# A change to a kernel

A Trainium2 kernel in raw Bass. Each change is traced through the code before it is run; then its result is given, and at the end why.

## The inputs

From the reference program:

~~~python
kernel_name = 'mk_xattn_ffn_d2_seqx_r8_64a6a6'
~~~

The reference program's inputs, by name, type and shape:

~~~text
x: float32 [4, 512, 128]
ctx_1024: float32 [4, 32, 128]
mask_BxS2_bf1: bool [4, 32]
L0_xattn_Wq: float32 [128, 128]
L0_xattn_bq: float32 [128]
L0_xattn_Wk: float32 [128, 128]
L0_xattn_bk: float32 [128]
L0_xattn_Wv: float32 [128, 128]
L0_xattn_bv: float32 [128]
L0_xattn_Wo: float32 [128, 128]
L0_xattn_bo: float32 [128]
L0_ffn_router_w: float32 [8, 128]
L0_ffn_w1: float32 [8, 128, 512]
L0_ffn_w2: float32 [8, 512, 128]
L1_xattn_Wq: float32 [128, 128]
L1_xattn_bq: float32 [128]
L1_xattn_Wk: float32 [128, 128]
L1_xattn_bk: float32 [128]
L1_xattn_Wv: float32 [128, 128]
L1_xattn_bv: float32 [128]
L1_xattn_Wo: float32 [128, 128]
L1_xattn_bo: float32 [128]
L1_ffn_router_w: float32 [128, 8]
L1_ffn_router_b: float32 [8]
L1_ffn_w1: float32 [8, 128, 1024]
L1_ffn_b1: float32 [8, 1024]
L1_ffn_w2: float32 [8, 512, 128]
L1_ffn_b2: float32 [8, 128]
~~~

## The kernel

This version passes the check below. Parts that the changes do not touch are left out, as marked.

~~~python
from contextlib import ExitStack
import numpy as np
import concourse.bass as bass
from concourse import mybir
from concourse.alu_op_type import AluOpType as ALU
ACT = mybir.ActivationFunctionType
F32 = mybir.dt.float32
F16 = mybir.dt.float16
BF16 = mybir.dt.bfloat16
I32 = mybir.dt.int32
U8 = mybir.dt.uint8
AX = mybir.AxisListType.X
P = 128
BATCH, SEQ, DIM = 4, 512, 128
KEYS, HEADS = 32, 16
HD = DIM // HEADS
TOKENS = BATCH * SEQ
TILES = TOKENS // P
GROUP = SEQ // P
GROUPS = TILES // GROUP
GW = GROUP * P
EXPERTS = 8
HID = 512
CH = HID // P
HK = HEADS * KEYS
HPC = P // KEYS
VW = HPC * (HD + 1)
BLOCK = 4
EPS = 1e-5
# ... lines 30 to 38 stand in the diff
    eng.wait_ge(sem, count + CREDIT)
def free(eng, sem, count):
# ... lines 41 to 61 stand in the diff
            if 0 <= step - lag < n:
                emit(step - lag)
def positive(eng, sem, count):
    if count > 0:
        eng.wait_ge(sem, count)
def build(nc, a, out):
    ctx = ExitStack()
    with ctx:
        def sb(name, shape, dt=F32):
            return ctx.enter_context(nc.sbuf_tensor(name, shape, dt))
        def sem(name):
            return ctx.enter_context(nc.semaphore(name))
        def cols(t, i, w=P):
            return t[:, bass.ds(i * w, w)]
        xn_dram = nc.dram_tensor("xn_rows", [TOKENS, DIM], F32, kind="Internal").ap()
        xx_dram = nc.dram_tensor("xn_x_rows", [TOKENS, 2 * DIM], F32, kind="Internal").ap()
        y_dram = nc.dram_tensor("expert_rows", [2 * TOKENS, DIM], F32, kind="Internal").ap()
        b1_dram = nc.dram_tensor("b1_parts", [3, EXPERTS * 2 * HID], BF16, kind="Internal").ap()
        b2_dram = nc.dram_tensor("b2_parts", [3, EXPERTS * DIM], BF16, kind="Internal").ap()
# ... lines 81 to 85 left out
        before = sb("before", [P, P], F16)
# ... lines 87 to 90 left out
        tile_no = sb("tile_no", [P, MAXT])
# ... lines 92 to 105 left out
        for L in range(2):
# ... lines 107 to 125 left out
        NB1, NB2 = EXPERTS * 2 * HID // P, EXPERTS * DIM // P
        bias_in = sb("bias_in", [P, NB1 + NB2])
        bias_left = sb("bias_left", [P, 2, NB1 + NB2])
        bias_parts = sb("bias_parts", [P, 3, NB1 + NB2], BF16)
        b1 = sb("b1", [3, EXPERTS * 2 * HID], BF16)
        b2 = sb("b2", [3, EXPERTS * DIM], BF16)
# ... lines 132 to 135 left out
        vareps, rstd, mr, nbias = (sb(n, [P, TILES]) for n in ("vareps", "rstd", "mr", "nbias"))
        vareps2, rstd2, mr2, nbias2 = (sb(n, [P, TILES]) for n in ("vareps2", "rstd2", "mr2", "nbias2"))
        xn = sb("xn", [P, 2 * GW])
# ... lines 139 to 159 left out
        cmp = sb("cmp", [P, EXPERTS * TILES])
        etile = sb("etile", [P, 4, EXPERTS])
        cmpj = sb("cmpj", [P, MAXT * EXPERTS])
        etabf = sb("etabf", [P, MAXT])
        etab = [sb("etab0", [P, MAXT], I32), sb("etab1", [P, MAXT], I32)]
        gate = [sb("gate0", [P, TILES]), sb("gate1", [P, TILES])]
        slotf = sb("slotf", [P, 2 * TILES])
        slot = [sb("slots_0", [P, 2 * TILES], I32), sb("slots_1", [P, 2 * TILES], I32)]
        slot_r = sb("slot_r", [P, 2 * TILES], I32)
        slot_j = sb("slot_j", [P, 2 * TILES], I32)
        rowf = sb("rowf", [P, 2 * TILES])
        colf = sb("colf", [P, 2 * TILES])
# ... lines 172 to 181 stand in the diff
        xkeep = sb("xkeep", [P, BLOCK * DIM])
        yout = xb
        psA = ctx.enter_context(nc.psum_tensor("psA", [P, 4 * 512], F32))
        psB = ctx.enter_context(nc.psum_tensor("psB", [P, 2 * 512], F32))
        psX = ctx.enter_context(nc.psum_tensor("psX", [P, 512], F32))
        psL = ctx.enter_context(nc.psum_tensor("psL", [P, 512], F32))
        def ps_scores(r):
            return psA[:, r * 512:r * 512 + HK]
        def ps_probsT(r):
            return psA[:, (2 + r) * 512:(2 + r) * 512 + HK]
# ... lines 192 to 198 stand in the diff
            "in_x0", "in_x1", "in_ctx", "in_w0", "in_w1", "in_b0", "in_small"))
        in_e0, in_e1, in_bias, parts_out, parts_in = map(sem, (
            "in_e0", "in_e1", "in_bias", "parts_out", "parts_in"))
        consts, zeroed = sem("consts"), sem("zeroed")
        ps_set, sb_set = sem("ps_set"), sem("sb_set")
        kT_ready, rep_ready = sem("kT_ready"), sem("rep_ready")
        mask_ready, kbd_ready = sem("mask_ready"), [sem("kbd0_ready"), sem("kbd1_ready")]
        vaug_ready = [sem("vaug0_ready"), sem("vaug1_ready")]
# ... lines 207 to 213 stand in the diff
        names = ["q_ps", "qT", "s_ps", "mx", "sh", "p", "pT_ps", "pT", "o_ps", "rs", "o", "oT_ps", "oT", "y_ps",
                 "x1", "xb", "stat2", "mv2", "veps2", "rstd2", "mr2", "nb2"]
        A = {n: sem(n) for n in names}
        landed = sem("landed")
        fnames = ["idx", "idx2", "keep", "T_ps", "xT", "h_ps", "act", "hid", "hT_ps", "hT", "y_ps", "y"]
# ... lines 219 to 225 stand in the diff
            "gpsimd": ("xb", "veps2", "rstd2", "mr2", "nb2"),
            "scalar": ("qT", "p", "pT", "oT"),
            "tensor": ("q_ps", "s_ps", "pT_ps", "o_ps", "oT_ps", "y_ps"),
            "vector": ("mx", "sh", "rs", "o", "x1", "stat2", "mv2"),
        }
        expert_makers = {
            "gpsimd": (("idx", "idx2"), ("idx", "idx2")), "tensor": (("T_ps", "h_ps", "hT_ps", "y_ps"),) * 2,
            "scalar": (("xT", "hid", "y"), ("xT", "act", "hT", "keep")), "vector": (("hT",), ("hid", "y")),
        }
        def give_credit(eng, name):
            for n in makers[name]:
                eng.sem_inc(A[n], CREDIT)
            for L in range(2):
                for n in expert_makers[name][L]:
                    eng.sem_inc(F[L][n], CREDIT)
        block = ctx.enter_context(nc.Block())
        @block.sync
        def _(sp):
            sp.sem_inc(landed, CREDIT)
            xr = a["x"].rearrange("b (t p) d -> p (b t) d", p=P)
            xv = x[:, :].rearrange("p (t d) -> p t d", d=DIM)
            sp.dma_start(ctx_sb[:, :], a["ctx_1024"].rearrange("b s d -> (b s) d")).then_inc(in_ctx, 16)
            sp.dma_start(xv[:, 0:GROUP, :], xr[:, 0:GROUP, :]).then_inc(in_x0, 16)
            for t, n in ((wk, "Wk"), (wv, "Wv"), (wq, "Wq"), (wo, "Wo")):
                sp.dma_start(t[0][:, :], a[f"L0_xattn_{n}"]).then_inc(in_w0, 16)
            sp.dma_start(xv[:, GROUP:, :], xr[:, GROUP:, :]).then_inc(in_x1, 16)
            for k, n in enumerate(("Wq", "Wk", "Wv", "Wo")):
                sp.dma_start(wload[:, k * DIM:(k + 1) * DIM], a[f"L1_xattn_{n}"]).then_inc(in_w1, 16)
            sp.dma_start(rw_in[:, :], a["L0_ffn_router_w"]).then_inc(in_w1, 16)
            sp.dma_start(bias_in[:, 0:NB1], a["L1_ffn_b1"].rearrange("e (q n) -> (e q) n", n=NB1)).then_inc(in_bias, 16)
            sp.dma_start(bias_in[:, NB1:], a["L1_ffn_b2"].rearrange("e (q n) -> (e q) n", n=NB2)).then_inc(in_bias, 16)
            for L, s_in in ((0, in_e0), (1, in_e1)):
                n1 = HID * (L + 1)
                sp.dma_start(w1[L][:, :].rearrange("p (e n) -> p e n", n=n1),
                             a[f"L{L}_ffn_w1"].rearrange("e c n -> c e n")).then_inc(s_in, 16)
                sp.dma_start(w2[L][:, :].rearrange("p (k d) -> p k d", d=DIM),
                             a[f"L{L}_ffn_w2"].rearrange("e (c p) d -> p (e c) d", p=P)).then_inc(s_in, 16)
# ... lines 263 to 290 stand in the diff
                pipelined(sp, SLOT_TILES[L], [(0, landed_rows)])
        @block.gpsimd
        def _(pool):
            give_credit(pool, "gpsimd")
# ... lines 295 to 298 left out
            pool.memset(carry[:, :], 1.0).then_inc(zeroed, 1)
            pool.memset(ones16[:, :], 1.0).then_inc(consts, 1)
            pool.memset(onesb[:, :], 1.0).then_inc(consts, 1)
            pool.memset(ones8[:, :], 1.0).then_inc(consts, 1)
# ... lines 303 to 308 stand in the diff
            for m, n, w in ((headmask, HEADS, HD), (groupmask, HPC, KEYS)):
                pool.affine_select(out=m[:, :], in_=m[:, :], compare_op=ALU.is_ge, fill=0.0, base=0,
                                   pattern=[[-w, n]], channel_multiplier=1).then_inc(zeroed, 1)
            pool.wait_ge(zeroed, 7)
            for m, n, w in ((headmask, HEADS, HD), (groupmask, HPC, KEYS)):
                pool.affine_select(out=m[:, :], in_=m[:, :], compare_op=ALU.is_ge, fill=0.0, base=w - 1,
                                   pattern=[[w, n]], channel_multiplier=-1).then_inc(consts, 1)
            pool.affine_select(out=before[:, :], in_=before[:, :], compare_op=ALU.is_gt, fill=0.0, base=0,
                               pattern=[[1, P]], channel_multiplier=-1).then_inc(consts, 1)
            pool.affine_select(out=carry[:, :], in_=carry[:, :], compare_op=ALU.not_equal, fill=0.0, base=0,
                               pattern=[[0, EXPERTS], [1, TILES]], channel_multiplier=0).then_inc(consts, 1)
            for t, pat, base, cm in (
                    (iota_row, [[1, P]], 0, 0), (iota_tiles, [[1, MAXT]], 0, 0), (tile_no, [[1, MAXT]], 0, 0),
                    (prefer, [[-1, EXPERTS]], EXPERTS, 0), (steps128, [[P, TILES]], 0, 0),
                    (token1[:, 0:TILES], [[P, TILES]], 1, 1), (token1[:, TILES:], [[-P, TILES]], -1, -1)):
                pool.iota(t[:, :], pat, base=base, channel_multiplier=cm,
                          allow_small_or_imprecise_dtypes=True).then_inc(consts, 1)
            def spread_keys(L, first):
                for b in range(first, BATCH):
                    pool.tensor_tensor(kbd[L][:, b * HK:(b + 1) * HK].rearrange("p (h k) -> p h k", h=HEADS),
                                       kT[L][:, b * KEYS:(b + 1) * KEYS].unsqueeze(1).to_broadcast([P, HEADS, KEYS]),
                                       headmask[:, :].unsqueeze(2).to_broadcast([P, HEADS, KEYS]),
                                       ALU.mult).then_inc(kbd_ready[L], 1)
            links = [0]
            def link(ins):
                links[0] += 1
                ins.then_inc(pchain, 1)
                pool.wait_ge(pchain, links[0])
            for L in range(2):
                D, N0 = A, L * TILES
                def norm_terms(g):
                    c = slice(g * GROUP, (g + 1) * GROUP)
                    m = mv[:, :].rearrange("p (t k) -> p k t", k=2)
                    pool.wait_ge(mv_ready, N0 + GROUP * (g + 1))
# ... lines 343 to 345 left out
                    pool.tensor_tensor(nbias[:, c], mr[:, c], minus_one[:, :].to_broadcast([P, GROUP]), ALU.mult
                                       ).then_inc(nb_ready, 1)
# ... lines 348 to 351 left out
                def norm_terms2(i, u, g):
# ... lines 353 to 361 left out
                    pool.tensor_tensor(rstd2[:, c], vareps2[:, c], minus_half[:, :].to_broadcast([P, GROUP]), ALU.pow
                                       ).then_inc(D["rstd2"], 1)
                    ready(pool, D["rstd2"], G0 + g + 1)
                    pool.tensor_tensor(mr2[:, c], m[:, 0, :], rstd2[:, c], ALU.mult).then_inc(D["mr2"], 1)
                    ready(pool, D["mr2"], G0 + g + 1)
                    pool.tensor_tensor(nbias2[:, c], mr2[:, c], minus_one[:, :].to_broadcast([P, GROUP]), ALU.mult
                                       ).then_inc(D["nb2"], 1)
# ... lines 369 to 373 left out
                pool.wait_ge(mv_ready, N0 + TILES)
# ... lines 375 to 377 left out
                if L == 0:
# ... lines 379 to 381 left out
                    pool.tensor_scalar(maskrow[0:1, :].rearrange("p (b h k) -> p b h k", b=BATCH, h=HEADS),
                                       maskf[0:1, :].rearrange("p (b k) -> p b k", b=BATCH).unsqueeze(2)
                                       .to_broadcast([1, BATCH, HEADS, KEYS]),
                                       -1.0, -FILL, ALU.add, ALU.mult).then_inc(mrow_ready, 1)
                NT = SLOT_TILES[L]
                pool.wait_ge(R[L]["index"], 1)
                for u in range(2):
                    pool.wait_ge(stored[u], 16 * 2 * (L + 1))
                if L == 1:
# ... lines 391 to 419 stand in the diff
        @block.scalar
        def _(act):
            def row(ap):
                return ap.rearrange("(a n) -> a n", a=1).partition_broadcast(P).rearrange("p a n -> p (a n)")
# ... lines 424 to 434 left out
            for L in range(2):
                D, N0 = A, L * TILES
                def normalise(n, rs, nb):
                    def emit(g):
                        if n % 2 == 0:
                            act.wait_ge(nb_ready, L * GROUPS + g + 1)
                        else:
                            ready(act, D["nb2"], L * GROUPS + g + 1)
# ... lines 443 to 453 stand in the diff
                        act.wait_ge(xT_ps, GROUPS * n + g + 1)
                        act.activation(xT[:, g * GW:(g + 1) * GW], ps_group[g % 2], ACT.Copy).then_inc(xT_ready, 1)
                    return emit
                def evac_q(i, u, g):
                    r = u % 2
                    ready(act, D["q_ps"], N0 + i + 1)
                    free(act, D["s_ps"], N0 + i - 1)
                    act.activation(qT[:, r * P:(r + 1) * P], ps_q, ACT.Identity, bias=bq[L][:, 0:1]).then_inc(D["qT"], 1)
                def exp(i, u, g):
                    r = u % 2
                    ready(act, D["sh"], N0 + i + 1)
                    free(act, D["pT_ps"], N0 + i - 1)
                    act.activation(probs[:, r * HK:(r + 1) * HK], shifted[:, r * HK:(r + 1) * HK], ACT.Exp,
                                   scale=SCALE).then_inc(D["p"], 1)
                def evac_p(i, u, g):
                    r = u % 2
                    ready(act, D["pT_ps"], N0 + i + 1)
                    free(act, D["o_ps"], N0 + i - 1)
                    act.activation(probsT[:, r * HK:(r + 1) * HK], ps_probsT(r), ACT.Copy
                                   ).then_inc(D["pT"], 1)
                def evac_o(i, u, g):
                    r = u % 2
                    ready(act, D["oT_ps"], N0 + i + 1)
                    free(act, D["y_ps"], N0 + i - 1)
                    act.activation(headsT[:, r * P:(r + 1) * P], ps_oT, ACT.Copy).then_inc(D["oT"], 1)
# ... lines 479 to 486 stand in the diff
                NT = SLOT_TILES[L]
                E = F[L]
                def gelu(j, u, g):
                    r = u % 2
                    ready(act, E["h_ps"], j + 1)
                    free(act, E["hT_ps"], j - 1)
                    act.activation(hid[:, r * HID:(r + 1) * HID], psA[:, r * 512:r * 512 + HID], ACT.Gelu
                                   ).then_inc(E["hid"], 1)
                def sigmoid(j, u, g):
                    r = u % 2
                    ready(act, E["h_ps"], j + 1)
                    free(act, E["hid"], j - 1)
                    act.activation(sig[:, r * HID:(r + 1) * HID], psA[:, (2 * r + 1) * 512:(2 * r + 2) * 512],
# ... lines 500 to 511 left out
                def keep_x(j, u, g):
                    act.wait_ge(gathered[L][u], 16 * (g + 1))
# ... lines 514 to 527 left out
        def _(dve):
            give_credit(dve, "vector")
            links = [0]
            def link(ins):
                links[0] += 1
                ins.then_inc(vchain, 1)
                dve.wait_ge(vchain, links[0])
            V = nc.vector
            evac = [0]
            def setup_evac(make):
                bank = setup_banks[evac[0] % 8]
                evac[0] += 1
                dve.wait_ge(ps_set, evac[0])
                make(bank).then_inc(sb_set, 1)
            def setup_keys_values(L):
                setup_evac(lambda ps: V.tensor_scalar(kT[L][:, :], ps, bk[L][:, 0:1], None, ALU.add))
                if L == 1:
                    dve.wait_ge(sb_set, evac[0])
                    dve.wait_ge(mask_ready, 1)
                    link(V.tensor_tensor(kT[1][:, :], kT[1][:, :], maskf[:, :], ALU.mult))
                    dve.sem_inc(kT_ready, 1)
                else:
                    dve.wait_ge(sb_set, evac[0])
                    dve.sem_inc(kT_ready, 1)
                    V.tensor_tensor(kbd[L][:, 0:HK].rearrange("p (h k) -> p h k", h=HEADS),
                                    kT[L][:, 0:KEYS].unsqueeze(1).to_broadcast([P, HEADS, KEYS]),
                                    headmask[:, :].unsqueeze(2).to_broadcast([P, HEADS, KEYS]),
                                    ALU.mult).then_inc(kbd_ready[L], 1)
                for b in range(BATCH):
                    setup_evac(lambda ps: V.tensor_tensor(vrows[:, b * DIM:(b + 1) * DIM], ps, bv[L][:, :], ALU.add))
                dve.wait_ge(sb_set, evac[0])
                va = vaug[L][:, :].rearrange("p (b h d) -> p b h d", b=BATCH, h=HEADS)
                for b in range(BATCH):
                    vc = va[:, b].rearrange("p (c h) d -> p c h d", c=CH)
                    vr = vrows[:, b * DIM:(b + 1) * DIM].rearrange("p (c h d) -> p c h d", c=CH, h=HPC)
                    V.tensor_tensor(vc[:, :, :, 0:HD], vr,
                                    groupmask[:, :].unsqueeze(1).unsqueeze(3).to_broadcast([P, CH, HPC, HD]),
                                    ALU.mult).then_inc(vaug_ready[L], 1)
                    V.tensor_copy(vc[:, :, :, HD], groupmask[:, :].unsqueeze(1).to_broadcast([P, CH, HPC])
                                  ).then_inc(vaug_ready[L], 1)
            def setup_layer1():
                dve.wait_ge(in_small, 16 * 7)
                for k, t in enumerate((wq, wk, wv, wo)):
                    setup_evac(lambda ps: V.tensor_copy(t[1][:, :], ps))
                setup_keys_values(1)
                dve.wait_ge(in_bias, 32)
                left = bias_in[:, :]
                for k in range(3):
                    link(V.tensor_copy(bias_parts[:, k, :], left))
                    if k < 2:
                        link(V.tensor_tensor(bias_left[:, k, :], left, bias_parts[:, k, :], ALU.subtract))
                        left = bias_left[:, k, :]
                dve.sem_inc(parts_ready, 1)
            def stats(L, g):
                tiles = range(g * GROUP, (g + 1) * GROUP)
                if L == 1:
                    dve.wait_ge(y_in[g % 2], 32 * (g // 2 + 1))
                    for k in range(2):
                        for t, i in enumerate(tiles):
                            xi = x[:, i * DIM:(i + 1) * DIM]
                            if k == 1:
                                dve.wait_ge(x_half, i + 1)
                            V.scalar_tensor_tensor(xi, ybuf[:, (((g % 2) * 2 + k) * GROUP + t) * DIM:
                                                            (((g % 2) * 2 + k) * GROUP + t + 1) * DIM],
                                                   gate[k][:, i:i + 1], xi, ALU.mult, ALU.add
                                                   ).then_inc((x_half, x_mixed)[k], 1)
                    dve.wait_ge(x_mixed, (g + 1) * GROUP)
                else:
                    dve.wait_ge(in_x0 if g == 0 else in_x1, 16)
                for i in tiles:
                    V.bn_stats(bst[:, 6 * i:6 * i + 6], x[:, i * DIM:(i + 1) * DIM]).then_inc(stat, 1)
# ... lines 599 to 604 stand in the diff
                          ctxT[:, :].rearrange("p (b k) -> p b k", b=BATCH).unsqueeze(2)
                          .to_broadcast([P, BATCH, HPC, KEYS])).then_inc(rep_ready, 1)
            stats(0, 0)
            dve.wait_ge(in_b0, 16 * 4)
            setup_keys_values(0)
# ... lines 610 to 617 stand in the diff
                    ready(dve, D["s_ps"], N0 + i + 1)
                    V.tensor_reduce(mx[:, r * HEADS:(r + 1) * HEADS], sc, axis=AX, op=ALU.max).then_inc(D["mx"], 1)
                    ready(dve, D["mx"], N0 + i + 1)
                    free(dve, D["p"], N0 + i - 1)
                    V.tensor_tensor(shifted[:, r * HK:(r + 1) * HK].rearrange("p (h k) -> p h k", h=HEADS), sc,
                                    mx[:, r * HEADS:(r + 1) * HEADS].unsqueeze(2).to_broadcast([P, HEADS, KEYS]),
                                    ALU.subtract).then_inc(D["sh"], 1)
                def normalise(i, u, g):
                    r = u % 2
                    po = ps_out.rearrange("p (h d) -> p h d", h=HEADS)
                    ready(dve, D["o_ps"], N0 + i + 1)
                    V.reciprocal(rsum[:, r * HEADS:(r + 1) * HEADS], po[:, :, HD]).then_inc(D["rs"], 1)
                    ready(dve, D["rs"], N0 + i + 1)
                    free(dve, D["oT_ps"], N0 + i - 1)
                    V.tensor_tensor(heads_out[:, r * DIM:(r + 1) * DIM].rearrange("p (h d) -> p h d", h=HEADS),
                                    po[:, :, 0:HD],
                                    rsum[:, r * HEADS:(r + 1) * HEADS].unsqueeze(2).to_broadcast([P, HEADS, HD]),
                                    ALU.mult).then_inc(D["o"], 1)
                def add(i, u, g):
                    ready(dve, D["y_ps"], N0 + i + 1)
                    ready(dve, D["xb"], N0 + i + 1)
                    V.tensor_tensor(cols(x, i), ps_y, xb[:, u * DIM:(u + 1) * DIM], ALU.add).then_inc(D["x1"], 1)
                    ready(dve, D["x1"], N0 + i + 1)
                    if u == 0:
                        free(dve, D["mr2"], L * GROUPS + g)
                    settle(dve, waited["vector"])
                    V.bn_stats(bst2[:, 6 * u:6 * u + 6], cols(x, i)).then_inc(D["stat2"], 1)
# ... lines 645 to 651 stand in the diff
                    return t.rearrange("p (t e) -> p t e", e=EXPERTS)
                def et(t):
                    return t.rearrange("p (e t) -> p e t", t=TILES)
                def over_e(t):
                    return t.unsqueeze(2).to_broadcast([P, TILES, EXPERTS])
                SUM, RM = red[:, 0, :], red[:, 1, :]
                dve.wait_ge(logit, N0 + TILES)
                if L == 0:
                    link(V.tensor_copy(lg[:, :], psL[:, 0:TE]))
                else:
                    link(V.tensor_tensor(te(lg[:, :]), te(psL[:, 0:TE]),
                                         rb[:, :].unsqueeze(1).to_broadcast([P, TILES, EXPERTS]), ALU.add))
# ... lines 664 to 677 left out
                dve.sem_inc(R[L]["onehot"], 1)
                if K == 2:
                    V.tensor_tensor(tmp[:, 0:TILES], tops[1], tops[0], ALU.subtract).then_inc(R[L]["gap"], 1)
                    dve.wait_ge(R[L]["exp"], 1)
# ... lines 682 to 684 left out
                dve.wait_ge(R[L]["prefix"], 1)
                link(V.tensor_copy(et(tot[:, :]), psL[:, 256:256 + TE].rearrange("p (t e) -> p e t", e=EXPERTS)))
                link(V.tensor_tensor_scan(incl[:, :], carry[:, :], tot[:, :], 0.0, ALU.mult, ALU.add))
                count = et(incl[:, :])[:, :, TILES - 1]
                link(V.tensor_tensor(et(cmp[:, :]), count.unsqueeze(2).to_broadcast([P, EXPERTS, TILES]),
                                     steps128[:, :].unsqueeze(1).to_broadcast([P, EXPERTS, TILES]), ALU.is_gt))
                ntile, upto, base = (etile[:, k, :] for k in range(3))
# ... lines 692 to 699 left out
                for k in range(K):
                    link(V.tensor_tensor(tmp[:, :], slotmat[:, :], oh[k][:, :], ALU.mult))
                    link(V.tensor_reduce(slotf[:, k * TILES:(k + 1) * TILES], te(tmp[:, :]), axis=AX, op=ALU.add))
# ... lines 703 to 708 left out
                col3 = colhot[:, 0:KT * NT].rearrange("p (q j) -> p q j", j=NT)
                link(V.tensor_tensor(col3, iota_tiles[:, 0:NT].unsqueeze(1).to_broadcast([P, KT, NT]),
                                     colf[:, 0:KT].unsqueeze(2).to_broadcast([P, KT, NT]), ALU.is_equal))
                link(V.tensor_tensor(col3, col3, token1[:, 0:KT].unsqueeze(2).to_broadcast([P, KT, NT]), ALU.mult))
# ... lines 713 to 736 stand in the diff
                    ready(dve, E["hT_ps"], j + 1)
                    free(dve, E["y_ps"], j - 1)
                    V.tensor_copy(hidT[:, r * HID:(r + 1) * HID], psB[:, r * 512:r * 512 + HID]
                                  ).then_inc(E["hT"], 1)
                def glu(j, u, g):
                    r = u % 2
                    ready(dve, E["act"], j + 1)
                    free(dve, E["hT_ps"], j - 1)
                    V.tensor_tensor(hid[:, r * HID:(r + 1) * HID], psA[:, 2 * r * 512:2 * r * 512 + HID],
                                    sig[:, r * HID:(r + 1) * HID], ALU.mult).then_inc(E["hid"], 1)
                def residual(j, u, g):
# ... lines 748 to 751 left out
                    V.tensor_tensor(yout[:, u * DIM:(u + 1) * DIM], psL[:, 0:DIM],
                                    xkeep[:, u * DIM:(u + 1) * DIM], ALU.add).then_inc(E["y"], 1)
# ... lines 754 to 758 left out
        def _(pe):
# ... lines 760 to 762 left out
            def setup(emit):
# ... lines 764 to 766 left out
                emit(setup_banks[n % 8]).then_inc(ps_set, 1)
                done[0] += 1
            def setup_keys_values(L):
                setup(lambda d: T.matmul(d, wk[L][:, :], ctxT[:, :], start=True, stop=True))
# ... lines 771 to 776 stand in the diff
                setup_keys_values(1)
                pe.wait_ge(sb_set, done[0])
            pe.wait_ge(consts, CONSTS)
            pe.wait_ge(in_ctx, 16)
# ... lines 781 to 786 left out
            setup(lambda d: T.transpose(d[:, 0:EXPERTS], rw_in[:, :], ident[0:EXPERTS, 0:EXPERTS]))
            pe.wait_ge(sb_set, done[0])
            for L in range(2):
                D, N0 = A, L * TILES
                def transpose_x(n):
# ... lines 792 to 798 stand in the diff
                        last.then_inc(xT_ps, 1)
                    return emit
                def logits(g):
                    pe.wait_ge(xT_ready, GROUPS * (2 * L + 1) + g + 1)
                    for i in range(g * GROUP, (g + 1) * GROUP):
                        T.matmul(psL[:, i * EXPERTS:(i + 1) * EXPERTS], xT[:, i * P:(i + 1) * P], rw[L][:, :],
                                 start=True, stop=True).then_inc(logit, 1)
                def queries(i, u, g):
                    free(pe, D["qT"], N0 + i)
# ... lines 808 to 824 left out
                def values(i, u, g):
                    r = u % 2
                    ready(pe, D["pT"], N0 + i + 1)
                    free(pe, D["o"], N0 + i)
                    for c in range(CH):
                        last = T.matmul(ps_out[:, c * VW:(c + 1) * VW],
                                        probsT[:, r * HK + c * P:r * HK + (c + 1) * P],
                                        vaug[L][:, bass.ds(g * CH * VW + c * VW, VW)], start=True, stop=True)
                    last.then_inc(D["o_ps"], 1)
                def transpose_o(i, u, g):
                    r = u % 2
                    ready(pe, D["o"], N0 + i + 1)
                    free(pe, D["x1"], N0 + i)
                    T.transpose(ps_oT, heads_out[:, r * DIM:(r + 1) * DIM], ident[:, :]).then_inc(D["oT_ps"], 1)
                def project(i, u, g):
# ... lines 840 to 854 stand in the diff
                T.matmul(psL[:, 256:256 + TE], ones16[:, :], oh16[:, :], start=True, stop=True
                         ).then_inc(R[L]["prefix"], 1)
                KT = TOPK[L] * TILES
                for q in range(KT):
                    pe.wait_ge(R[L]["hots"], q + 1)
                    last = T.matmul(psL[:, 384:384 + NT], rowhot[:, q * P:(q + 1) * P],
                                    colhot[:, q * NT:(q + 1) * NT], start=q == 0, stop=q == KT - 1)
# ... lines 862 to 870 stand in the diff
                W = (L + 1) * DIM
                def transpose_rows(j, u, g):
                    r = u % 2
                    pe.wait_ge(gathered[L][u], 16 * (g + 1))
                    free(pe, E["xT"], j)
                    T.transpose(ps_xT, rows[:, u * W:u * W + DIM], ident[:, :]).then_inc(E["T_ps"], 1)
                def up(j, u, g):
                    r = u % 2
                    e = pe.value_load(etab[L][0:1, bass.ds(j, 1)], min_val=0, max_val=EXPERTS - 1)
                    ready(pe, E["xT"], j + 1)
                    free(pe, E["hid"], j - 1)
                    for k in range(L + 1):
                        dst = psA[:, ((L + 1) * r + k) * 512:((L + 1) * r + k) * 512 + HID]
# ... lines 884 to 897 left out
                def down(j, u, g):
# ... lines 899 to 902 left out
                    dst = psL[:, 0:DIM]
# ... lines 904 to 930 left out
~~~

## The check

Each version is built for the chip and then run in the instruction-level simulator with its race detector on. The run must end, and the outputs must be finite and agree with the reference within bounds. A version can fail by a data race, a semaphore race, a deadlock, NaN or inf, wrong values, a read of memory that it has not written, or a refusal by the build. The simulator fills memory that was never written with NaN and refuses most reads of bytes that still belong to an earlier tile.

## Change 1, to the kernel above

~~~diff
--- before.py
+++ after.py
@@ -30,9 +30,10 @@
 SCALE = float(HD) ** -0.5
 FILL = -1e8 / SCALE
 TOPK = (2, 1)
-CONSTS = 18
+CONSTS = 22
 SLOT_TILES = tuple(k * TILES + EXPERTS - 1 for k in TOPK)
 MAXT = max(SLOT_TILES)
+MAXI = -(-MAXT // 4) * 4
 DMA = 16
 CREDIT = BLOCK
 def ready(eng, sem, count):
@@ -41,21 +42,23 @@
     eng.wait_ge(sem, count + CREDIT)
 def settle(eng, sem):
     eng.sem_inc(sem, 1)
-def pipelined(eng, n, stages):
+def pipelined(eng, n, stages, block=BLOCK, tail=None):
     most = max(lag for lag, _ in stages)
-    assert most <= BLOCK
-    def block(b, steps):
-        for s in range(steps):
+    assert most <= block
+    def steps(b, count):
+        for s in range(count):
             for lag, emit in stages:
-                item = b * BLOCK + (s - lag)
+                item = b * block + (s - lag)
                 if isinstance(item, int) and not 0 <= item < n:
                     continue
-                emit(item, (s - lag) % BLOCK, b + (s - lag) // BLOCK)
-    block(0, BLOCK)
-    full = n // BLOCK
+                emit(item, (s - lag) % block, b + (s - lag) // block)
+            if tail and isinstance(b, int) and b * block + s >= n:
+                tail(b * block + s - n)
+    steps(0, block)
+    full = n // block
     with eng.Fori(1, full) as b:
-        block(b, BLOCK)
-    block(full, n - full * BLOCK + most)
+        steps(b, block)
+    steps(full, n - full * block + most)
 def skewed(n, stages):
     for step in range(n + max(lag for lag, _ in stages)):
         for lag, emit in stages:
@@ -172,10 +175,10 @@
         rowhot = xT[:, :].bitcast(F16)
         colhot = sb("colhot", [P, 2 * TILES * MAXT], F16)
         tabf = sb("tabf", [P, 3 * MAXT])
-        gidx = [sb("gidx0", [P, MAXT], I32), sb("gidx1", [P, MAXT], I32)]
-        sidx = [sb("sidx0", [P, MAXT], I32), sb("sidx1", [P, MAXT], I32)]
-        idx_ring = sb("idx_ring", [P, BLOCK], I32)
-        idx2_ring = sb("idx2_ring", [P, BLOCK], I32)
+        gidx = [sb("gidx0", [P, MAXI], I32), sb("gidx1", [P, MAXI], I32)]
+        sidx = [sb("sidx0", [P, MAXI], I32), sb("sidx1", [P, MAXI], I32)]
+        idx_ring = sb("idx_ring", [P, 2 * BLOCK], I32)
+        idx2_ring = sb("idx2_ring", [P, 2 * BLOCK], I32)
         rows = sb("rows", [P, BLOCK * 2 * DIM])
         slotsT = sb("slotsT", [P, 2 * P])
         sig, hid, hidT = shifted, probs, probsT
@@ -192,7 +195,7 @@
         ps_out = psB[:, 0:CH * VW]
         ps_oT, ps_y = psB[:, 512:512 + P], psB[:, 512 + P:512 + P + DIM]
         ps_xT, ps_q = psX[:, 0:P], psX[:, 0:P]
-        ps_group = [psA[:, 2 * 512:3 * 512], psA[:, 3 * 512:4 * 512]]
+        ps_group = [psA[:, 0:512], psA[:, 512:2 * 512]]
         setup_banks = [psA[:, k * 512:k * 512 + P] for k in range(4)] + [psB[:, 0:P], psB[:, 512:512 + P],
                                                                          psX[:, 0:P], psL[:, 0:P]]
         in_x0, in_x1, in_ctx, in_w0, in_w1, in_b0, in_small = map(sem, (
@@ -207,7 +210,8 @@
         parts_ready, mrow_ready = sem("parts_ready"), sem("mrow_ready")
         vchain = sem("vchain")
         stat, mv_ready, pchain = sem("stat"), sem("mv_ready"), sem("pchain")
-        nb_ready, xn_ready, xT_ps, xT_ready = sem("nb_ready"), sem("xn_ready"), sem("xT_ps"), sem("xT_ready")
+        nb_ready, xT_ps, xT_ready = sem("nb_ready"), sem("xT_ps"), sem("xT_ready")
+        xn_ready = [sem("xn_ready_act"), sem("xn_ready_dve")]
         logit, x_mixed, x_half = sem("logit"), sem("x_mixed"), sem("x_half")
         y_in = [sem("y_in0"), sem("y_in1")]
         stored, stored_x = [sem("stored0"), sem("stored1")], sem("stored_x")
@@ -219,7 +223,7 @@
         F = [{n: sem(f"f_{n}_{L}") for n in fnames} for L in range(2)]
         gathered = [[sem(f"gathered{L}_{u}") for u in range(BLOCK)] for L in range(2)]
         written = [[sem(f"written{L}_{u}") for u in range(BLOCK)] for L in range(2)]
-        R = [{n: sem(f"r_{n}_{L}") for n in ("gap", "exp", "onehot", "prefix", "hots", "table", "index")}
+        R = [{n: sem(f"r_{n}_{L}") for n in ("gap", "exp", "onehot", "prefix", "hots", "table", "index", "experts", "sindex")}
              for L in range(2)]
         waited = {n: sem(f"waited_{n}") for n in ("gpsimd", "vector")}
         makers = {
@@ -263,28 +267,29 @@
             y_rows = y_dram.rearrange("(k g t p) d -> p k g t d", p=P, t=GROUP, g=GROUPS)
             for L in range(2):
                 if L == 1:
+                    sp.wait_ge(vaug_ready[1], 2 * BATCH)
                     for g in range(GROUPS):
                         positive(sp, x_mixed, GROUP * (g - 1))
                         for k in range(2):
                             sp.dma_start(ybuf[:, ((g % 2) * 2 + k) * GW:((g % 2) * 2 + k + 1) * GW]
                                          .rearrange("p (t d) -> p t d", d=DIM), y_rows[:, k, g]).then_inc(y_in[g % 2], 16)
-                    for g in range(GROUPS):
-                        ready(sp, A["x1"], TILES + GROUP * (g + 1))
-                        sp.dma_start(xx_dram[g * GW:(g + 1) * GW, DIM:].rearrange("(t p) d -> p t d", p=P),
-                                     xv[:, g * GROUP:(g + 1) * GROUP, :]).then_inc(stored_x, 16)
-                dst = xn_dram if L == 0 else xx_dram[:, 0:DIM]
-                for g in range(GROUPS):
-                    sp.wait_ge(xn_ready, TILES * (2 * L + 1) + GROUP * (g + 1))
-                    sp.dma_start(dst[g * GW:(g + 1) * GW, :].rearrange("(t p) d -> p t d", p=P),
-                                 xn[:, (g % 2) * GW:(g % 2 + 1) * GW].rearrange("p (t d) -> p t d", d=DIM)
-                                 ).then_inc(stored[g % 2], 16)
-                if L == 0:
                     sp.wait_ge(parts_ready, 1)
                     sp.dma_start(b1_dram.rearrange("k (p n) -> p k n", p=P), bias_parts[:, :, 0:NB1]).then_inc(parts_out, 16)
                     sp.dma_start(b2_dram.rearrange("k (p n) -> p k n", p=P), bias_parts[:, :, NB1:]).then_inc(parts_out, 16)
                     sp.wait_ge(parts_out, 32)
                     sp.dma_start(b1[:, :], b1_dram).then_inc(parts_in, 16)
                     sp.dma_start(b2[:, :], b2_dram).then_inc(parts_in, 16)
+                dst = xn_dram if L == 0 else xx_dram[:, 0:DIM]
+                for g in range(GROUPS):
+                    if L == 1:
+                        ready(sp, A["x1"], TILES + GROUP * (g + 1))
+                        sp.dma_start(xx_dram[g * GW:(g + 1) * GW, DIM:].rearrange("(t p) d -> p t d", p=P),
+                                     xv[:, g * GROUP:(g + 1) * GROUP, :]).then_inc(stored_x, 16)
+                    for h in range(2):
+                        sp.wait_ge(xn_ready[h], (TILES * (2 * L + 1) + GROUP * (g + 1)) // 2)
+                    sp.dma_start(dst[g * GW:(g + 1) * GW, :].rearrange("(t p) d -> p t d", p=P),
+                                 xn[:, (g % 2) * GW:(g % 2 + 1) * GW].rearrange("p (t d) -> p t d", d=DIM)
+                                 ).then_inc(stored[g % 2], 16)
                 def landed_rows(j, u, g):
                     sp.wait_ge(written[L][u], 16 * (g + 1))
                     sp.sem_inc(landed, 1)
@@ -303,6 +308,8 @@
             pool.memset(minus_half[:, :], -0.5).then_inc(consts, 1)
             pool.memset(eps[:, :], EPS).then_inc(consts, 1)
             pool.memset(minus_one[:, :], -1.0).then_inc(consts, 1)
+            for t in (*gidx, *sidx):
+                pool.memset(t[:, :], 0).then_inc(consts, 1)
             pool.wait_ge(zeroed, 5)
             pool.affine_select(out=ident[:, :], in_=ident[:, :], compare_op=ALU.not_equal, fill=1.0, base=0,
                                pattern=[[-1, P]], channel_multiplier=1).then_inc(consts, 1)
@@ -391,29 +398,36 @@
                     pool.wait_ge(stored_x, 16 * GROUPS)
                 W = (L + 1) * DIM
                 src = xn_dram if L == 0 else xx_dram
+                def fetch(name, ring, table, j, u, g):
+                    if u % 4 == 0:
+                        pool.tensor_copy(ring[:, u:u + 4], table[:, bass.ds(j, 4)]).then_inc(F[L][name], 1)
+                    return 2 * g + u // 4 + 1
                 def gather(j, u, g):
+                    v = u % BLOCK
                     free(pool, F[L]["T_ps"], j + 1 - BLOCK)
                     if L == 1:
                         free(pool, F[L]["keep"], j + 1 - BLOCK)
-                    pool.tensor_copy(idx_ring[:, u:u + 1], gidx[L][:, bass.ds(j, 1)]).then_inc(F[L]["idx"], 1)
-                    ready(pool, F[L]["idx"], j + 1)
+                    fetched = fetch("idx", idx_ring, gidx[L], j, u, g)
+                    ready(pool, F[L]["idx"], fetched)
                     settle(pool, waited["gpsimd"])
-                    pool.indirect_dma_start(rows[:, u * W:(u + 1) * W], None, src,
+                    pool.indirect_dma_start(rows[:, v * W:(v + 1) * W], None, src,
                                             bass.IndirectOffsetOnAxis(ap=idx_ring[:, u:u + 1], axis=0)
-                                            ).then_inc(gathered[L][u], 16)
-                last_row = pool.to_reg(TOKENS - 1)
+                                            ).then_inc(gathered[L][v], 16)
                 dst, rows_out = (y_dram, 2 * TOKENS) if L == 0 else (out_rows, TOKENS)
                 last_row = pool.to_reg(rows_out - 1)
                 def scatter(j, u, g):
+                    v = u % BLOCK
+                    if isinstance(j, int) and j == 0:
+                        pool.wait_ge(R[L]["sindex"], 1)
                     ready(pool, F[L]["y"], j + 1)
-                    pool.tensor_copy(idx2_ring[:, u:u + 1], sidx[L][:, bass.ds(j, 1)]).then_inc(F[L]["idx2"], 1)
-                    ready(pool, F[L]["idx2"], j + 1)
+                    fetched = fetch("idx2", idx2_ring, sidx[L], j, u, g)
+                    ready(pool, F[L]["idx2"], fetched)
                     settle(pool, waited["gpsimd"])
                     pool.indirect_dma_start(dst, bass.IndirectOffsetOnAxis(ap=idx2_ring[:, u:u + 1], axis=0),
-                                            yout[:, u * DIM:(u + 1) * DIM], None,
+                                            yout[:, v * DIM:(v + 1) * DIM], None,
                                             bounds_check=last_row, oob_is_err=False
-                                            ).then_inc(written[L][u], 16)
-                pipelined(pool, NT, [(0, gather), (4, scatter)])
+                                            ).then_inc(written[L][v], 16)
+                pipelined(pool, NT, [(0, gather), (6, scatter)], block=2 * BLOCK)
                 if L == 0:
                     pool.wait_ge(kT_ready, 2)
                     spread_keys(1, 0)
@@ -443,11 +457,11 @@
                         positive(act, xT_ps, GROUPS * n + g - 1)
                         if g >= 2 and n % 2:
                             act.wait_ge(stored[g % 2], 16 * (2 * L + g // 2))
-                        for t in range(GROUP):
+                        for t in range(GROUP // 2):
                             i = g * GROUP + t
                             act.activation(xn[:, ((g % 2) * GROUP + t) * P:((g % 2) * GROUP + t + 1) * P],
                                            x[:, i * DIM:(i + 1) * DIM], ACT.Identity, bias=nb[:, i:i + 1],
-                                           scale=rs[:, i:i + 1]).then_inc(xn_ready, 1)
+                                           scale=rs[:, i:i + 1]).then_inc(xn_ready[0], 1)
                     return emit
                 def evac_x(n):
                     def emit(g):
@@ -479,8 +493,13 @@
                 skewed(GROUPS, [(0, normalise(2 * L, rstd, nbias)), (1, evac_x(2 * L))])
                 if L == 0:
                     act.wait_ge(in_b0, 16 * 4)
-                pipelined(act, TILES, [(4, evac_o), (0, evac_q), (1, exp), (2, evac_p)])
-                skewed(GROUPS, [(0, normalise(2 * L + 1, rstd2, nbias2)), (1, evac_x(2 * L + 1))])
+                norm, evac = normalise(2 * L + 1, rstd2, nbias2), evac_x(2 * L + 1)
+                def normalise_rest(k):
+                    norm(k)
+                    if k:
+                        evac(k - 1)
+                pipelined(act, TILES, [(4, evac_o), (0, evac_q), (1, exp), (2, evac_p)], tail=normalise_rest)
+                evac(GROUPS - 1)
                 if L == 0:
                     act.wait_ge(R[L]["gap"], 1)
                     act.activation(gexp[:, :], tmp[:, 0:TILES], ACT.Exp).then_inc(R[L]["exp"], 1)
@@ -599,6 +618,22 @@
                 dve.wait_ge(stat, L * TILES + (g + 1) * GROUP)
                 for i in tiles:
                     V.bn_aggr(mv[:, 2 * i:2 * i + 2], bst[:, 6 * i:6 * i + 6]).then_inc(mv_ready, 1)
+            def normalise_half(n, rs, nb):
+                def emit(g):
+                    L = n // 2
+                    if n % 2 == 0:
+                        dve.wait_ge(nb_ready, L * GROUPS + g + 1)
+                    else:
+                        ready(dve, A["nb2"], L * GROUPS + g + 1)
+                    positive(dve, xT_ps, GROUPS * n + g - 1)
+                    if g >= 2 and n % 2:
+                        dve.wait_ge(stored[g % 2], 16 * (2 * L + g // 2))
+                    for t in range(GROUP // 2, GROUP):
+                        i = g * GROUP + t
+                        V.tensor_scalar(xn[:, ((g % 2) * GROUP + t) * P:((g % 2) * GROUP + t + 1) * P],
+                                        x[:, i * DIM:(i + 1) * DIM], rs[:, i:i + 1], nb[:, i:i + 1],
+                                        ALU.mult, ALU.add).then_inc(xn_ready[1], 1)
+                return emit
             setup_evac(lambda ps: V.tensor_copy(ctxT[:, :], ps))
             dve.wait_ge(sb_set, 1)
             V.tensor_copy(ctxrep[:, :].rearrange("p (b r k) -> p b r k", b=BATCH, r=HPC),
@@ -610,8 +645,15 @@
             setup_evac(lambda ps: V.tensor_copy(rw[0][:, :], ps[:, 0:EXPERTS]))
             for L in range(2):
                 D, N0 = A, L * TILES
-                for g in range(1 - L, GROUPS):
-                    stats(L, g)
+                if L == 1:
+                    setup_layer1()
+                half = normalise_half(2 * L, rstd, nbias)
+                for g in range(GROUPS):
+                    if L or g:
+                        stats(L, g)
+                    if g:
+                        half(g - 1)
+                half(GROUPS - 1)
                 def shift(i, u, g):
                     r = u % 2
                     sc = ps_scores(r).rearrange("p (h k) -> p h k", h=HEADS)
@@ -645,7 +687,8 @@
                     ready(dve, D["stat2"], N0 + i + 1)
                     settle(dve, waited["vector"])
                     V.bn_aggr(mv2[:, 2 * u:2 * u + 2], bst2[:, 6 * u:6 * u + 6]).then_inc(D["mv2"], 1)
-                pipelined(dve, TILES, [(1, shift), (3, normalise), (4, add)])
+                pipelined(dve, TILES, [(1, shift), (3, normalise), (4, add)],
+                          tail=normalise_half(2 * L + 1, rstd2, nbias2))
                 K = TOPK[L]
                 NT = SLOT_TILES[L]
                 def te(t):
@@ -713,24 +756,24 @@
                 for q in range(KT):
                     V.tensor_scalar(rowhot[:, q * P:(q + 1) * P], iota_row[:, :], rowf[:, q:q + 1], None,
                                     ALU.is_equal).then_inc(R[L]["hots"], 1)
-                cj = cmpj[:, 0:NT * EXPERTS].rearrange("p (j e) -> p j e", e=EXPERTS)
-                link(V.tensor_tensor(cj, upto.unsqueeze(1).to_broadcast([P, NT, EXPERTS]),
-                                     tile_no[:, 0:NT].unsqueeze(2).to_broadcast([P, NT, EXPERTS]), ALU.is_le))
-                link(V.tensor_reduce(etabf[:, 0:NT], cj, axis=AX, op=ALU.add))
-                link(V.tensor_scalar(etab[L][:, 0:NT], etabf[:, 0:NT], float(EXPERTS - 1), None, ALU.min))
                 rows_out = K * TOKENS
                 dve.wait_ge(R[L]["table"], 1)
                 tab, mag, pad = (tabf[:, k * MAXT:k * MAXT + NT] for k in range(3))
                 link(V.tensor_copy(tab, psL[:, 384:384 + NT]))
                 link(V.scalar_tensor_tensor(mag, tab, -1.0, tab, ALU.mult, ALU.max))
                 link(V.tensor_scalar(gidx[L][:, 0:NT], mag, -1.0, 0.0, ALU.add, ALU.max))
+                dve.sem_inc(R[L]["index"], 1)
+                cj = cmpj[:, 0:NT * EXPERTS].rearrange("p (j e) -> p j e", e=EXPERTS)
+                link(V.tensor_tensor(cj, upto.unsqueeze(1).to_broadcast([P, NT, EXPERTS]),
+                                     tile_no[:, 0:NT].unsqueeze(2).to_broadcast([P, NT, EXPERTS]), ALU.is_le))
+                link(V.tensor_reduce(etabf[:, 0:NT], cj, axis=AX, op=ALU.add))
+                link(V.tensor_scalar(etab[L][:, 0:NT], etabf[:, 0:NT], float(EXPERTS - 1), None, ALU.min))
+                dve.sem_inc(R[L]["experts"], 1)
                 link(V.tensor_scalar(pad, tab, 0.0, 2.0 * rows_out, ALU.is_equal, ALU.mult))
                 link(V.scalar_tensor_tensor(pad, mag, -1.0, pad, ALU.add, ALU.add))
                 link(V.tensor_scalar(tab, tab, 0.0, float(TOKENS), ALU.is_lt, ALU.mult))
                 link(V.tensor_tensor(sidx[L][:, 0:NT], tab, pad, ALU.add))
-                dve.sem_inc(R[L]["index"], 1)
-                if L == 0:
-                    setup_layer1()
+                dve.sem_inc(R[L]["sindex"], 1)
                 E = F[L]
                 def evac_h(j, u, g):
                     r = u % 2
@@ -771,6 +814,7 @@
                 for b in range(BATCH):
                     setup(lambda d: T.matmul(d, ctxrep[:, b * P:(b + 1) * P], wv[L][:, :], start=True, stop=True))
             def setup_layer1():
+                ready(pe, F[0]["y"], SLOT_TILES[0])
                 for k in range(4):
                     setup(lambda d: T.transpose(d, wload[:, k * DIM:(k + 1) * DIM], ident[:, :]))
                 pe.wait_ge(sb_set, done[0])
@@ -792,7 +836,7 @@
                     def emit(g):
                         positive(pe, xT_ready, GROUPS * n + g - 1)
                         for t in range(GROUP):
-                            pe.wait_ge(xn_ready, TILES * n + GROUP * g + t + 1)
+                            pe.wait_ge(xn_ready[t // 2], (TILES * n + GROUP * g) // 2 + t % 2 + 1)
                             last = T.transpose(ps_group[g % 2][:, t * P:(t + 1) * P],
                                                xn[:, ((g % 2) * GROUP + t) * P:((g % 2) * GROUP + t + 1) * P],
                                                ident[:, :])
@@ -840,15 +884,26 @@
                     r = u % 2
                     ready(pe, D["oT"], N0 + i + 1)
                     T.matmul(ps_y, headsT[:, r * P:(r + 1) * P], wo[L][:, :], start=True, stop=True).then_inc(D["y_ps"], 1)
+                if L == 1:
+                    setup_layer1()
                 skewed(GROUPS, [(0, transpose_x(2 * L))])
                 pe.wait_ge(xT_ready, GROUPS * (2 * L + 1))
                 pe.wait_ge(kbd_ready[L], BATCH)
                 pe.wait_ge(vaug_ready[L], 2 * BATCH)
                 if L == 1:
                     pe.wait_ge(mrow_ready, 1)
+                transpose = transpose_x(2 * L + 1)
+                def transpose_rest(k):
+                    if k == 1:
+                        ready(pe, D["sh"], N0 + TILES)
+                    if k >= 1:
+                        transpose(k - 1)
+                    if k >= 2:
+                        logits(k - 2)
                 pipelined(pe, TILES, [(1, scores), (4, transpose_o), (3, values), (0, queries), (2, transpose_p),
-                                      (4, project)])
-                skewed(GROUPS, [(0, transpose_x(2 * L + 1)), (1, logits)])
+                                      (4, project)], tail=transpose_rest)
+                transpose_rest(GROUPS)
+                logits(GROUPS - 1)
                 NT = SLOT_TILES[L]
                 pe.wait_ge(R[L]["onehot"], 1)
                 T.matmul(psL[:, 128:128 + TE], before[:, :], oh16[:, :], start=True, stop=True)
@@ -862,9 +917,7 @@
                 last.then_inc(R[L]["table"], 1)
                 E = F[L]
                 H = (L + 1) * HID
-                pe.wait_ge(R[L]["index"], 1)
-                if L == 0:
-                    setup_layer1()
+                pe.wait_ge(R[L]["experts"], 1)
                 pe.wait_ge((in_e0, in_e1)[L], 32)
                 if L == 1:
                     pe.wait_ge(parts_in, 32)
~~~

### Trace

1. Hunks in order.
- Constants: CONSTS 18 to 22, and MAXI = ceil(39/4)*4 = 40.
- `pipelined`: gains `block` and `tail`.
- Index buffers: gidx/sidx become 40 wide, the rings 8 wide.
- `ps_group`: moves from psA banks 2,3 to banks 0,1.
- Semaphores: `xn_ready` becomes a pair; R gains "experts" and "sindex".
- sync: waits on vaug_ready[1]; bias parts move to L=1; x stores merge with xn stores.
- gpsimd: four memsets; indices fetched four at a time; scatter lag 6 with block 8.
- scalar: normalises half of each group; the second normalise moves into the tail.
- vector: `normalise_half`; `setup_layer1` moves to the start of L=1; the index is published before the experts.
- tensor: transposes and logits in the tail; waits on experts; `setup_layer1` moves.

2. Does CONSTS agree? The consts increments are ones16, onesb, ones8, minus_half, eps, minus_one (6), ident (7), two masks (9), before and carry (11), seven iotas (18). `for t in (*gidx, *sidx)` adds 4, giving 22. The vector write of gidx comes after `R[L]["table"]`, from a tensor queue that began with `pe.wait_ge(consts, CONSTS)`, so the memset precedes it.

3. `pipelined` with the default block of 4: n=16, full=4, Fori covers b=1..3, and then steps(4, 4) runs. `isinstance(b, int)` keeps the tail out of Fori, and b=0 reaches only 3. The tail therefore gets k=0..3, after the stages of steps 16..19. Gpsimd at L=0: n=39, full=4, Fori 1..3 reaches item 31, then steps(4, 13) gives gathers 32..38 and scatters 26..38. At L=1: n=23, full=2, steps(2, 13) gives scatters 10..22. All items are issued once.

4. Fetch counts: `return 2 * g + u // 4 + 1`. Tile 0 gives 1, tile 4 gives 2, tile 8 (g=1, u=0) gives 3, tile 38 (g=4, u=6) gives 10; the fetches number ceil(39/4)=10. The last fetch is ds(36,4), which reads columns 36..39; column 39 is outside NT but was memset to 0. At L=1 the last is ds(20,4), inside 40. No unwritten bytes are read.

5. Does a fetch overwrite ring entries that a gather still reads? At tile j, ring entries belong to j-8..j-5. `free(pool, F[L]["T_ps"], j + 1 - BLOCK)` with the credit of 4 needs T_ps of tile j-4, which the tensor engine makes after `gathered[L][u]`. T_ps is in order, so gathers up to j-4 have landed. For scatter, `ready(pool, F[L]["y"], j + 1)` means yout slot j%4 was rewritten. The lines for y's wait on landed are left out, but old slot reuse at distance 4 needs the same fact, and it covers j-5.

6. `gathered[L][v]` and `written[L][v]` use v = u % 4. Tile j increments slot j%4 and consumers count j//4+1, which agrees. Scatter j=0 is static at s=6, so the "sindex" wait is emitted; later fetches follow it on the queue. Can the longer lag hang? Gather j needs T_ps (and keep) of j-4. Y of j-4 at most needs landed j-8, and gpsimd has by then issued scatter j-7. The ring of waits does not close.

7. xn split. Per phase each half gets 8 increments. Sync waits `(TILES * (2 * L + 1) + GROUP * (g + 1)) // 2`: L=0, g=0 gives 10, that is 8 from phase 0 and 2. Tensor: `xn_ready[t // 2]` at `(16n+4g)//2 + t%2 + 1`: n=1, g=0, t=2 gives 9. Each semaphore has one incrementing engine, so no wait can be met by the other engine's work.

8. Operands of `V.tensor_scalar`: two fp32 [P,1] scalars of one dtype, as the Trainium skill's VectorE page asks, all in SBUF. rstd2 precedes nbias2 on gpsimd through `ready` waits, so nb2 covers both. For xn reuse, both engines wait xT_ps `GROUPS * n + g - 1`: n=1, g=0 needs 3, so group 2 of phase 0, the last reader of slot 0, is done; odd phases at g>=2 also wait on `stored`.

9. Bank question: transposes now hit psA banks 0,1, where scores live. Even phase: scores start after `pe.wait_ge(xT_ready, GROUPS * (2 * L + 1))`, so all evacuations are over. Odd phase: the first transpose is at k=1, behind `ready(pe, D["sh"], N0 + TILES)`; shift 15 is the last score reader, and mx precedes it. probsT remains in banks 2,3. The PSUM page warns that two engines on one bank and quadrant raise an error; groups alternate banks and `positive(pe, xT_ready, GROUPS * n + g - 1)` guards reuse.

10. Tail deadlock, by step.
- Step 16: scalar does exp 15 and norm(0); vector does shift 15 and half(0).
- Step 17: tensor does values 14, transpose_p 15, project 13, then transpose(0). Vector's normalise 14 and add 13 and scalar's evac_o 13 need only stages before that transpose. Scalar then does norm(1) and evac(0).
- Step 18: values 15 needs evac_p 15, which is before norm(1). Project 14 needs evac_o 14, after evac(0), after transpose(0). Transpose(1) uses half(1) of vector step 17. Logits(0) uses evac(0).
- Step 19: project 15 needs evac_o 15, after evac(1), after transpose(1). Vector's half(3) stands after add 15, and nb2 of group 3 follows mv2.
- transpose_rest(4), evac(3) and logits(3) finish. No cycle.

11. Does evac in the tail overwrite xT that queries read? Queries 15 is issued at step 15, ahead of transpose(0), and tensor matmuls complete in order, so xT_ps covers it. Psl for logits is unused in attention; the ps_oT and ps_y banks are in psB.

12. Moved `setup_layer1`: tensor waits `ready(pe, F[0]["y"], SLOT_TILES[0])`, so every expert read of psA, psB, psX and psL that feeds y 39 is over. Vector reaches it after its own expert loop, and the ps_set/sb_set order is unchanged. Gpsimd waits kT_ready 2 after its scatters; the only gpsimd semaphore that vector itself waits on there is mask_ready, whose line is unseen. Vector's half(g) at L=1 follows stats(1, g+1); half(2) needs xT_ps 9, from transpose(0), whose inputs are already issued.

13. wload, ctxrep and vrows are now read later. Their allocations are among left-out lines, so an alias cannot be excluded. Sync's `sp.wait_ge(vaug_ready[1], 2 * BATCH)` before the ybuf loads orders those against the setup. Bias parts: parts_ready comes from the same `setup_layer1`, before stats, and sync's y loads ahead of it wait only on x_mixed, which vector reaches after setup. No hang.

14. Early "index": gathers may run while vector makes etab and sidx. Tensor's `value_load` of etab stands behind "experts", and the tab copy out of psL precedes it too, so `down`'s write to the bank of psL cannot meet vector's read of the table. The removed tensor wait on "index" is thereby covered.

15. Weighing: no fault followed from the printed lines. The riskiest new access is the odd-phase transpose into score bank 0, closed by `ready(pe, D["sh"], N0 + TILES)`. Unseen aliases of wload, ctxrep or vrows are the residual risk. The forecast is a pass.

Verdict before the run: it passes the check (chance of passing: 79 in 100).

### Result

The version passed the check.

## Why change 1 passed

A near version failed with a data race:

~~~text
PsumBankConflict: PSUM bank conflict (core 0): Activation READ(psL) and the earlier PE WRITE(psL) both use PSUM bank 7, partitions 0-31, and nothing orders them: the earlier instruction is PE instruction #672 and engine Activation is only synchronized with PE instructions through #671.
Prior Instruction I-4099 :  PE Matmult out=[dt.float32@psL_set:[[512, 128], [1, 128]]] in=[dt.float32@ident_set:[[128, 128], [1, 128]], dt.float32@ybuf_set:[[2048, 128], [1, 128]]] start_tensor_calc=True stop_tensor_calc=True is_transpose=True tile_size=(128, 128) tile_position=(0, 0)  update:S[ps_set]++1
[cut]
~~~

From that version to this one:

~~~diff
--- before.py
+++ after.py
@@ -280,10 +280,10 @@
                     sp.dma_start(b1[:, :], b1_dram).then_inc(parts_in, 16)
                     sp.dma_start(b2[:, :], b2_dram).then_inc(parts_in, 16)
-                    for g in range(GROUPS):
+                dst = xn_dram if L == 0 else xx_dram[:, 0:DIM]
+                for g in range(GROUPS):
+                    if L == 1:
                         ready(sp, A["x1"], TILES + GROUP * (g + 1))
                         sp.dma_start(xx_dram[g * GW:(g + 1) * GW, DIM:].rearrange("(t p) d -> p t d", p=P),
                                      xv[:, g * GROUP:(g + 1) * GROUP, :]).then_inc(stored_x, 16)
-                dst = xn_dram if L == 0 else xx_dram[:, 0:DIM]
-                for g in range(GROUPS):
                     for h in range(2):
                         sp.wait_ge(xn_ready[h], (TILES * (2 * L + 1) + GROUP * (g + 1)) // 2)
@@ -815,4 +815,5 @@
                     setup(lambda d: T.matmul(d, ctxrep[:, b * P:(b + 1) * P], wv[L][:, :], start=True, stop=True))
             def setup_layer1():
+                ready(pe, F[0]["y"], SLOT_TILES[0])
                 for k in range(4):
                     setup(lambda d: T.transpose(d, wload[:, k * DIM:(k + 1) * DIM], ident[:, :]))
~~~

The weakest place is the moved layer-1 setup on the tensor queue. Vector makes seven setup evacuations in layer 0 (one ctxT, five in `setup_keys_values(0)`, one rw), so the next setup matmul takes `setup_banks[7]`, which is `psL[:, 0:P]`. Layer-0 expert outputs are written to the same columns (`dst = psL[:, 0:DIM]`), and scalar makes "y" from them.

`ready(pe, F[0]["y"], SLOT_TILES[0])` holds the tensor engine until all 39 "y" increments exist (SLOT_TILES[0] = 32 + 7), so scalar's last psL read has completed.

The near version lacks that line. Its message names Activation READ(psL) against a PE transpose into psL that increments ps_set, on bank 7, with Activation synchronized only through #671 while the write is #672. The pair is likely the last y evacuation and the first layer-1 setup transpose; the message does not print the Activation instruction itself. The sb_set waits ahead of that transpose count only vector's layer-0 evacuations, made before the expert loop, so they could not order scalar's last y read.

The rule is in the message and in the skill's PSUM page: two engines on one bank and quadrant must be ordered. Before the change, setup ran ahead of the layer-0 expert loop on tensor, so its first psL write had no earlier y read to collide with. A chip run is not run.

The trace in hindsight. Step 12 decided the psL pair: it quotes the "y" wait and says it ends the expert reads of psL, though it did not work out that the first setup bank is psL. Step 15 ranked the score-bank transpose as riskiest instead.

Step 13 is false in "wait only on x_mixed": for groups 0 and 1, `positive(sp, x_mixed, GROUP * (g - 1))` has counts -4 and 0 and makes no wait; those loads stand behind `sp.wait_ge(vaug_ready[1], 2 * BATCH)`.

Steps 5, 12 and 13 leaned on left-out lines (y's wait, mask_ready, allocations). The message settles one doubt: the setup transpose reads ybuf, so wload shares its memory, and the vaug_ready wait is needed. The pass closes the other doubts for the simulator only.

To carry over. When setup work that rotates through PSUM banks is moved behind a loop, find each bank it takes, the first one included, and check that its engine is ordered after the last accesses of the other engines to that bank, whichever engines those are.
